# A change to a kernel

A Trainium2 kernel in raw Bass. Each change is traced through the code before it is run; then its result is given, and at the end why.

## The inputs

From the reference program:

~~~python
kernel_name = 'mk_metaformer_d2_conv_nchw512_r4_e0ccdc'
~~~

The reference program's inputs, by name, type and shape:

~~~text
x: float32 [16, 128, 24, 24]
L0_conv_codebook: float32 [1024]
L0_conv_bias: float32 [128]
L0_ffn_Wg: float32 [128, 8]
L0_ffn_W1: float32 [8, 128, 512]
L0_ffn_W2: float32 [8, 512, 128]
L1_conv_bias: float32 [128]
L1_conv_up_filter: float32 [12]
L1_conv_down_filter: float32 [12]
L1_ffn_router_w: float32 [128, 8]
L1_ffn_w1: float32 [8, 128, 256]
L1_ffn_w2: float32 [8, 256, 128]
L1_ffn_w3: float32 [8, 128, 256]
~~~

## The kernel

This version passes the check below. Parts that the changes do not touch are left out, as marked.

~~~python
from contextlib import ExitStack, contextmanager
import numpy as np
import concourse.bass as bass
from concourse import mybir
F32 = mybir.dt.float32
F32R = mybir.dt.float32r
BF16 = mybir.dt.bfloat16
I32 = mybir.dt.int32
U32 = mybir.dt.uint32
ALU = mybir.AluOpType
ACT = mybir.ActivationFunctionType
AX = mybir.AxisListType
P = 128
IMAGES, SIDE = 16, 24
PIXELS = SIDE * SIDE
TOKENS = IMAGES * PIXELS
TILES = TOKENS // P
EXPERTS = 8
FF = 512
BLOCKS = 2 * TILES + EXPERTS
TABLE = BLOCKS + 8
REGION = TOKENS + P
SPARE = TABLE - 2 * TILES
PAY = 132
DEST, WEIGHT = P, P + 1
NORM_STEPS, PICK_STEPS, PLACE_STEPS = 3, 5, 4
CGS, CIN = 5, 26
CP = CGS * SIDE
# ... lines 29 to 32 left out
NW = SIDE * IMAGES
KLEN = TAPS * CP
WRING, NRING = 4, 3
ROWS = 5
TPX = ROWS * SIDE
QT = 5
IG = 4
IMAGE_GROUPS = IMAGES // IG
GROUPS = IMAGE_GROUPS * QT
NC = IG * P
CHOICES = 2 * IG
# ... lines 44 to 47 left out
PPX = 2 * UP
N_UP = 2 * ROWS + 4
N_DOWN = 2 * ROWS
GAIN = float(np.sqrt(2.0))
# ... lines 52 to 60 left out
def pixels(q):
    return (ROWS if q < QT - 1 else SIDE - ROWS * (QT - 1)) * SIDE
# ... lines 63 to 65 left out
def need(eng, sem, value, beat=None):
    if isinstance(value, int) and value <= 0:
        return
    eng.wait_ge(sem, value)
    if beat is not None:
        eng.sem_inc(beat, 1)
# ... lines 72 to 85 left out
class Chain:
    def __init__(self, eng, sem, base=0):
        self.eng, self.sem, self.base, self.n = eng, sem, base, 0
    def after(self, ins, beat=None):
        ins.then_inc(self.sem, 1)
        self.n += 1
        need(self.eng, self.sem, self.base + self.n, beat)
def conv0_phase(nc, io, r, xs, x):
    with ExitStack() as ctx:
        sb = lambda n, s, d=F32: ctx.enter_context(nc.sbuf_tensor(n, s, d))
        sem = ctx.enter_context(stage_semaphores(nc, ""))
        cen = sb("c0_cen", [P, NW, CIN])
        part, rstd = sb("c0_part", [P, NW]), sb("c0_rstd", [P, NW])
# ... lines 99 to 106 left out
        ps = [ctx.enter_context(nc.psum_tensor(f"c0_acc{i}", [P, 512], F32)) for i in range(4)]
# ... lines 108 to 110 left out
        (cleared, ones_set, summed, mean_ready, centred, squared, var_summed, var_ready, var_eps, std_ready, inverted, rstd_ready,
         before_ready) = (sem("c0_" + n) for n in ("cleared", "ones", "summed", "mean", "centred", "squared", "var_summed", "var",
# ... lines 113 to 119 left out
        def _(sp):
# ... lines 121 to 129 left out
        def _(pool):
            nc.gpsimd.memset(sq[LAST_P:CP, :, LAST_CIN:CIN], 0.0).then_inc(cleared, 1)
            pool.wait_ge(cleared, 1)
            nc.gpsimd.memset(nrm[:, :, :, 0:HALO, :].rearrange("p s g w t -> p (s g) w t"), 0.0).then_inc(cleared, 1)
            nc.gpsimd.memset(nrm[:, :, :, HALO + SIDE:, :].rearrange("p s g w t -> p (s g) w t"), 0.0).then_inc(cleared, 1)
            nc.gpsimd.memset(r.ones[:], 1.0).then_inc(ones_set, 1)
            pool.wait_ge(cleared, 3)
            pool.wait_ge(ones_set, 1)
            pool.wait_ge(rstd_ready, 1)
            for i in range(CIN):
                if i >= NRING:
                    pool.wait_ge(split_ready, i - NRING + 1)
                nc.gpsimd.tensor_tensor(nrm[0:CP, i % NRING, :, HALO:HALO + SIDE, :].rearrange("p g w t -> p g (w t)"),
                                        cen[0:CP, :, i].rearrange("p (g n) -> p g n", g=IMAGE_GROUPS),
                                        rstd[0:CP, :].rearrange("p (g n) -> p g n", g=IMAGE_GROUPS), ALU.mult).then_inc(normed, 1)
        @block.scalar
        def _(act):
# ... lines 147 to 153 left out
            act.dma_start(r.blank[:].rearrange("p e c -> p (e c)"), io["blank"]).then_inc(route_consts, 16)
            act.dma_start(xs[EXPERTS * REGION:, :], io["blank_rows"]).then_inc(blank_in, 16)
# ... lines 156 to 160 left out
            def high_w(i):
# ... lines 162 to 164 left out
                nc.scalar.activation(wh[0:CP, i % 2], wring[0:CP, i % WRING], ACT.Copy).then_inc(wh_ready, 1)
            def high_x(i):
                act.wait_ge(normed, i + 1)
                nc.scalar.activation(ph[0:CP, i % 2], nrm[0:CP, i % NRING], ACT.Copy).then_inc(ph_ready, 1)
            def scale_out(i):
                act.wait_ge(acc_ready, i + 1)
                acc = ps[i % 4][0:CP, 0:NW].rearrange("p (a b t) -> p a b t", b=2, t=IG)
                for odd in range(2):
                    ins = nc.scalar.activation(acc[:, :, odd, :], acc[:, :, odd, :], ACT.Identity, bias=bias[0:CP, i:i + 1],
                                               scale=osign[0:CP, (i + odd) % 2:(i + odd) % 2 + 1])
                ins.then_inc(scaled, 1)
# ... lines 176 to 178 left out
            nc.scalar.activation(rstd[0:CP], rstd[0:CP], ACT.Sqrt).then_inc(std_ready, 1)
            for i in range(2):
                high_w(i)
            act.wait_ge(cleared, 3)
# ... lines 183 to 193 left out
        def _(pe):
# ... lines 195 to 199 left out
            def variance(q):
                pe.wait_ge(var_summed, q + 1)
                nc.tensor.matmul(ps_stat[q][0:CP, Q:2 * Q], mean_w[0:CP], part[0:CP, quarter(q)], start=True, stop=True
                                 ).then_inc(var_ready, 1)
# ... lines 204 to 209 left out
            for i in range(CIN):
# ... lines 211 to 215 left out
                for n in range(3 * TAPS):
                    kw, (w, v) = n // 3, parts[n % 3]
                    ins = nc.tensor.matmul(ps[i % 4][0:CP, 0:NW], w[0:CP, h, kw * CP:(kw + 1) * CP], v[0:CP, h, :, kw:kw + SIDE, :].rearrange("p g w t -> p g (w t)"),
                                           start=n == 0, stop=n == 3 * TAPS - 1)
                ins.then_inc(acc_ready, 1)
        @block.vector
        def _(dve):
            def add_up(q):
                dve.wait_ge(x_in[q], 16)
                nc.vector.tensor_reduce(part[0:CP, quarter(q)], x[0:CP, quarter(q), :], AX.X, ALU.add).then_inc(summed, 1)
# ... lines 226 to 230 left out
            def sum_squares(q):
                if q == 0:
                    dve.wait_ge(cleared, 1)
                dve.wait_ge(squared, q + 1)
                nc.vector.tensor_reduce(part[0:CP, quarter(q)], sq[0:CP, quarter(q), :], AX.X, ALU.add).then_inc(var_summed, 1)
            def add_eps(q):
                dve.wait_ge(var_ready, q + 1)
# ... lines 238 to 246 left out
            def add_out(i):
                dve.wait_ge(scaled, i + 1)
                nc.vector.tensor_tensor(x[0:CP, :, i], ps[i % 4][0:CP, 0:NW], x[0:CP, :, i], ALU.add).then_inc(acc_free, 1)
# ... lines 250 to 268 left out
            dve.wait_ge(std_ready, 1)
            nc.vector.reciprocal(rstd[0:CP], rstd[0:CP]).then_inc(inverted, 1)
            dve.wait_ge(inverted, 1)
            nc.vector.tensor_tensor(rstd[0:CP], rstd[0:CP], check[0:CP], ALU.mult).then_inc(rstd_ready, 1)
# ... lines 273 to 285 left out
class Routing:
    def __init__(self, nc, ctx):
        sb = lambda n, s, d=F32: ctx.enter_context(nc.sbuf_tensor(n, s, d))
        self.x = sb("x", [P, GROUPS, IG, P])
        self.ident = sb("ident", [P, P])
        self.before = sb("before", [P, P], BF16)
        self.ones = sb("ones", [P, P], BF16)
        self.blank = sb("blank", [P, EXPERTS, PAY])
# ... lines 294 to 300 stand in the diff
        self.gl = sb("gl", [P, N_UP * PPX], F32R)
        self.down = sb("down", [P, N_DOWN * TPX])
class ExpertWeights:
    def __init__(self, nc, ctx, layer):
        sb = lambda n, d=F32: ctx.enter_context(nc.sbuf_tensor(f"{n}_{layer}", [P, EXPERTS * FF], d))
        self.w1h, self.w1l, self.w2 = sb("w1h", F32R), sb("w1l", F32R), sb("w2")
        self.w1f = self.w1l[:].bitcast(F32)
def weights_load(wt, eng, io, layer, w_in):
    k2 = FF // P if layer == 0 else FF // P // 2
# ... lines 310 to 320 stand in the diff
def norm_measure(m, dve, ig, q, x):
    nc, px, g = m.nc, pixels(q), QT * ig + q
    ch = Chain(dve, m.chain, NORM_STEPS * g)
    for t in range(IG):
        ins = nc.vector.bn_stats(m.stats[0:px, t, :], x[:, t, :])
    ch.after(ins, m.beat)
# ... lines 327 to 348 stand in the diff
                                     ).then_inc(m.shifted, 1)
def norm_apply_by_act(m, act, ig, q, out, x):
    px = pixels(q)
    need(act, m.shifted, QT * ig + q + 1, m.act_beat)
    for t in range(IG):
        ins = m.nc.scalar.activation(out[:, t, :], x[:, t, :], ACT.Identity, bias=m.shift[0:px, t:t + 1],
                                     scale=m.rstd[0:px, t:t + 1])
    ins.then_inc(m.applied, 1)
class Router:
    def __init__(self, nc, ctx, sem, r, layer, xs, one_table=True):
# ... lines 359 to 380 stand in the diff
         self.tail_ready, self.tails, self.cleared, self.dve_beat) = (
            sem(f"route_{n}") for n in ("chain", "pool_beat", "xn", "turned", "xnt", "logits", "picked", "gap", "exp",
                             "rank", "slot", "counted", "tail", "tails", "cleared", "dve_beat"))
# ... lines 384 to 407 stand in the diff
    px = pixels(q)
    need(act, ro.norm.applied, QT * ig + q + 1)
    ro.nc.scalar.activation(ro.xn[0:px, q, 1, :, 0:P], ro.xn[0:px, q, 0, :, 0:P], ACT.Copy).then_inc(ro.xn_ready, 1)
def route_turn(ro, pe, ig, q):
    px, g = pixels(q), QT * ig + q
    need(pe, ro.norm.applied, g + 1)
    need(pe, ro.xnt_ready, g)
    for t in range(IG):
        ins = ro.nc.tensor.transpose(ro.ps_t[:, t * P:t * P + px], ro.xn[0:px, q, 0, t, 0:P], ro.r.ident[0:px, 0:px])
    ins.then_inc(ro.turned, 1)
def route_copy_turned(ro, act, ig, q):
    px, g = pixels(q), QT * ig + q
# ... lines 420 to 423 left out
def route_logits(ro, pe, ig, q):
    px, g = pixels(q), QT * ig + q
    need(pe, ro.xnt_ready, g + 1)
    need(pe, ro.picked_ready, g)
    for t in range(IG):
        ins = ro.nc.tensor.matmul(ro.ps_l[0:px, t * EXPERTS:(t + 1) * EXPERTS], ro.xnt[:, t, 0:px],
                                    ro.r.wg[:, ro.layer, :], start=True, stop=True)
    ins.then_inc(ro.logits_ready, 1)
def route_pick(ro, dve, ig, q):
    nc, px, g = ro.nc, pixels(q), QT * ig + q
    ch = Chain(dve, ro.chain, (PICK_STEPS + PLACE_STEPS) * g)
    need(dve, ro.logits_ready, g + 1, ro.dve_beat)
    cols = lambda t: ro.ps_l[0:px, t * EXPERTS:(t + 1) * EXPERTS]
    for t in range(IG):
        ins = nc.vector.max(ro.top[0:px, t, :], cols(t))
# ... lines 439 to 449 stand in the diff
def route_exponent(ro, act, ig, q):
    px, g = pixels(q), QT * ig + q
    need(act, ro.gap_ready, g + 1)
    ro.nc.scalar.activation(ro.ex[0:px], ro.gap[0:px], ACT.Exp).then_inc(ro.exp_ready, 1)
def route_ranks(ro, pe, ig, q, tb=None):
    nc, px, g = ro.nc, pixels(q), QT * ig + q
    need(pe, ro.picked_ready, g + 1)
    if tb is not None and isinstance(ig, int) and (ig, q) == FIRST_REST:
        nc.tensor.matmul(ro.ps_rank[:, IG * EXPERTS:(IG + 1) * EXPERTS], ro.r.ones[:], ro.earlier[:], start=True, stop=True
                         ).then_inc(tb.part_counted, 1)
    out = lambda t: ro.ps_rank[0:px, t * EXPERTS:IG * EXPERTS]
    nc.tensor.matmul(out(0), ro.r.before[0:px, 0:px], ro.picked[0:px].rearrange("p t e -> p (t e)"), start=True, stop=False)
# ... lines 462 to 466 left out
def route_place(ro, dve, ig, q):
    nc, px, g = ro.nc, pixels(q), QT * ig + q
    ch = Chain(dve, ro.chain, (PICK_STEPS + PLACE_STEPS) * g + PICK_STEPS)
# ... lines 470 to 476 left out
    rank = ro.rank[0:px].rearrange("p (t e) -> p t e", e=EXPERTS).unsqueeze(2).to_broadcast([px, IG, 2, EXPERTS])
# ... lines 478 to 483 left out
def route_scatter(ro, pool, ig, q):
    px, g = pixels(q), QT * ig + q
    need(pool, ro.xn_ready, g + 1, ro.pool_beat)
    need(pool, ro.slot_ready, g + 1, ro.pool_beat)
    for t in range(IG):
        for k in range(2):
            c = 2 * t + k
            ro.nc.gpsimd.indirect_dma_start(ro.xs, bass.IndirectOffsetOnAxis(ap=ro.slot[0:px, q, c:c + 1], axis=0),
                                              ro.xn[0:px, q, k, t, :], None).then_inc(ro.scattered[q], 16)
def route_count_all(ro, pe):
    pe.wait_ge(ro.chain, (PICK_STEPS + PLACE_STEPS) * GROUPS)
    ro.nc.tensor.matmul(ro.ps_rank[:, 0:EXPERTS], ro.r.ones[:], ro.earlier[:], start=True, stop=True
                          ).then_inc(ro.counted, 1)
def route_make_table(ro, dve):
    nc, r = ro.nc, ro.r
    ch = Chain(dve, ro.chain, (PICK_STEPS + PLACE_STEPS) * GROUPS)
    dve.wait_ge(ro.counted, 1)
    ch.after(nc.vector.tensor_copy(ro.count[:], ro.ps_rank[:, 0:EXPERTS]))
    nc.vector.tensor_tensor(ro.tail_i[:], ro.count[0:1], r.region[0:1, 0:EXPERTS], ALU.add).then_inc(ro.tail_ready, 1)
# ... lines 503 to 528 left out
class Tables:
# ... lines 530 to 533 left out
    def __init__(self, nc, ctx, sem, ro, r, room):
        sb = lambda n, s, d=F32: ctx.enter_context(nc.sbuf_tensor(f"tables_{n}", s, d))
        self.nc, self.ro, self.r = nc, ro, r
        n, m = self.PART, self.TABLE_END
        self.part = (sb("wide", [1, n, EXPERTS], BF16), *(sb(k, [1, n])[:] for k in ("expert", "pack", "past", "past_e")))
        cut = lambda at, size: room[:, at:at + size]
        self.rest = (cut(0, m * EXPERTS).rearrange("p (t e) -> p t e", e=EXPERTS),
                     *(cut(m * (EXPERTS + k), m) for k in range(4)))
        self.below, self.sums = sb("below", [1, EXPERTS, EXPERTS]), sb("sums", [1, EXPERTS, EXPERTS])
        self.n_i, self.n, self.upto = sb("n_i", [1, EXPERTS], I32), sb("n", [1, EXPERTS]), sb("upto", [1, EXPERTS])
        self.done = sb("done", [1, EXPERTS + 1])
        self.chain, self.part_ready, self.rest_ready, self.part_counted = (
            sem("table_" + k) for k in ("chain", "part", "rest", "part_counted"))
        self.steps = 0
def tables_chain(tb, dve):
    ch = Chain(dve, tb.chain, tb.steps)
# ... lines 550 to 560 left out
def tables_passed(tb, dve, ch, scratch, size, at):
    wide, expert, _, _, past_e = scratch
# ... lines 563 to 566 left out
def tables_rows(tb, dve, ch, scratch, size, first, n, begin, ready):
    nc, (wide, _, _, past, past_e) = tb.nc, scratch
# ... lines 569 to 575 left out
    nc.vector.tensor_scalar(tb.r.table[:, 0, first:first + size], past[:, 0:size], float(P), None, ALU.mult).then_inc(ready, 1)
def tables_pack(tb, dve, ch, scratch, size, first, ready):
    nc, (_, expert, pack, _, _) = tb.nc, scratch
# ... lines 579 to 584 left out
    nc.vector.tensor_copy(tb.r.table[:, 1, first:first + n], pack[:, 0:n]).then_inc(ready, 1)
def tables_part(tb, dve, step):
    nc, ro, ch = tb.nc, tb.ro, tables_chain(tb, dve)
# ... lines 588 to 605 left out
def tables_rest(tb, dve, step):
    nc, ro, r, ch = tb.nc, tb.ro, tb.r, tables_chain(tb, dve)
    if step == 0:
        need(dve, ro.counted, 1)
        ch.after(nc.vector.tensor_copy(ro.count[0:1], ro.ps_rank[0:1, 0:EXPERTS]))
        nc.vector.tensor_tensor(ro.tail_i[:], ro.count[0:1], r.region[0:1, 0:EXPERTS], ALU.add).then_inc(ro.tail_ready, 1)
# ... lines 612 to 626 left out
def route_store_tail(ro, sp, e):
# ... lines 628 to 630 left out
    sp.dma_start(ro.xs[bass.ds(end, P), :], ro.r.blank[:, e, :]).then_inc(ro.tails, 16)
def route_finish(ro, pool):
    for q in range(QT):
        pool.wait_ge(ro.scattered[q], 16 * CHOICES * IMAGE_GROUPS)
def route0_phase(nc, io, r, wt, xs, c0_x, x1d):
    with ExitStack() as ctx:
        sem = ctx.enter_context(stage_semaphores(nc, "r0_"))
        ro = Router(nc, ctx, sem, r, 0, xs)
# ... lines 639 to 649 left out
        def _(sp):
            store_x(sp, 0)
            def load(ig, q):
                if q == 0:
                    sp.wait_ge(x_out[ig], 16)
                if ig:
                    sp.wait_ge(ro.norm.applied, QT * (ig - 1) + q + 1)
# ... lines 657 to 674 left out
        @block.scalar
        def _(act):
            act.wait_ge(x_out[0], 16)
            for ig in range(1, IMAGE_GROUPS):
                store_x(act, ig)
# ... lines 680 to 687 stand in the diff
            route_exponent(ro, act, *LAST)
            act.wait_ge(w_in, 32)
            nc.scalar.activation(wt.w1h[:], wt.w1f, ACT.Copy).then_inc(w_split, 1)
            act.wait_ge(g_ready, 1)
            nc.scalar.activation(r.gh[:], fa[:], ACT.Copy).then_inc(gh_ready, 1)
        @block.gpsimd
        def _(pool):
# ... lines 695 to 698 left out
        def _(pe):
# ... lines 700 to 709 left out
        def _(dve):
            def step(ig, q):
                last = before(ig, q)
                need(dve, x_in[q], 16 * CGS * (ig + 1), ro.norm.beat)
                norm_measure(ro.norm, dve, ig, q, r.x[0:pixels(q), bass.ds(QT * ig + q, 1)].rearrange("p a t c -> p (a t) c"))
# ... lines 715 to 721 stand in the diff
            route_pick(ro, dve, *LAST)
            dve.wait_ge(factors_in, 64)
            nc.vector.scalar_tensor_tensor(fa[:], fa[:], 4.0, fb[:], ALU.mult, ALU.mult).then_inc(g_ready, 1)
            route_place(ro, dve, *LAST)
            route_make_table(ro, dve)
            nc.vector.tensor_tensor(r.down[:], r.down[:], down_b[:], ALU.mult)
            dve.wait_ge(gh_ready, 1)
            nc.vector.tensor_tensor(r.gl[:], fa[:], r.gh[:].bitcast(F32), ALU.subtract)
            dve.wait_ge(w_split, 1)
            nc.vector.tensor_tensor(wt.w1l[:], wt.w1f, wt.w1h[:].bitcast(F32), ALU.subtract)
class Experts:
    U, AHEAD = 8, 7
    STEPS = BLOCKS // U
    def __init__(self, nc, sem, r, wt, layer, xs, ys, sbuf, psum, turn_b=None):
        self.nc, self.r, self.wt, self.layer, self.xs, self.ys, self.turn_b = nc, r, wt, layer, xs, ys, turn_b
        self.chunks = FF // P if layer == 0 else FF // P // 2
        self.hid = self.chunks * P
        self.xg, self.dest, self.weight, self.xh, self.xl, self.gate, self.h, self.ht, self.y = sbuf
        self.ps_x, self.ps_h, self.ps_ht, self.ps_y = psum
        self.x_in = [sem(f"x_in{s}") for s in range(self.U)]
        self.stored = [sem(f"stored{s}") for s in range(self.U)]
        (self.x_turned, self.x_split, self.h_ready, self.gated, self.hid_ready, self.h_turned, self.ht_ready, self.y_done,
         self.y_ready, self.hi_done, self.pool_beat) = (
            sem(n) for n in ("x_turned", "x_split", "h_ready", "gated", "hid_ready", "h_turned", "ht_ready", "y_done",
                             "y_ready", "hi_done", "pool_beat"))
# ... lines 747 to 763 left out
def experts_load(ex, sp, second_part=None, besides=None):
    U, AHEAD = ex.U, ex.AHEAD
    row = lambda b: sp.value_load(ex.r.table[0:1, 0, bass.ds(b, 1)], min_val=0, max_val=EXPERTS * REGION + (SPARE - 1) * P)
    def load(b, slot, again):
# ... lines 768 to 770 left out
        sp.dma_start(ex.xg[:, slot, :], ex.xs[bass.ds(start, P), :]).then_inc(ex.x_in[slot], 16)
# ... lines 772 to 781 left out
def experts_scatter(ex, pool):
    U = ex.U
# ... lines 784 to 786 left out
        ex.nc.gpsimd.indirect_dma_start(ex.ys, bass.IndirectOffsetOnAxis(ap=ex.dest[:, s:s + 1], axis=0),
                                        ex.y[:, s, :], None).then_inc(ex.stored[s], 16)
# ... lines 789 to 791 left out
def experts_multiply(ex, pe, second_part=None, room=None, before_steps=None):
# ... lines 793 to 799 left out
    def turn_x(b, s, turn_no, early):
# ... lines 801 to 805 left out
        nc.tensor.transpose(ex.ps_x[s % 2][:, 0:P], ex.xg[:, s % U, 0:P], r.ident[:]).then_inc(x_turned, 1)
# ... lines 807 to 817 left out
    def turn_h(b, s, early):
# ... lines 819 to 823 left out
        for c in range(chunks):
            ins = nc.tensor.transpose(ex.ps_ht[s % 2][:, c * P:(c + 1) * P], ex.h[:, s % 2, c * P:(c + 1) * P], r.ident[:])
        ins.then_inc(h_turned, 1)
    def second_product(b, s, w, early):
# ... lines 828 to 832 left out
        for c in range(chunks):
            ins = nc.tensor.matmul(ex.ps_y[s % 2][:, 0:P], ex.ht[:, s % 2, c * P:(c + 1) * P],
                                   wt.w2[:, bass.ds(w + c * P, P)], start=c == 0, stop=c == chunks - 1)
        ins.then_inc(y_done, 1)
# ... lines 837 to 872 left out
def experts_activate(ex, act):
    nc, U, layer = ex.nc, ex.U, ex.layer
# ... lines 875 to 885 left out
    def answer(b, s):
        act.wait_ge(ex.y_done, b + 1)
        nc.scalar.activation(ex.y[:, s % U, :], ex.ps_y[s % 2][:, 0:P], ACT.Copy,
                             scale=ex.weight[:, s % U:s % U + 1]).then_inc(ex.y_ready, 1)
    activate(0, 0, True)
    activate(1, 1, True)
    def step(it, s, first):
        b = U * it + s
        if not (first and s == 0):
# ... lines 895 to 898 left out
def experts_split(ex, dve, besides=None):
    nc, U, layer, hid = ex.nc, ex.U, ex.layer, ex.hid
    def split(b, s, turn_no, early):
        dve.wait_ge(ex.x_turned, b + 1)
        if not early:
            dve.wait_ge(ex.h_ready, b - 1)
# ... lines 905 to 911 stand in the diff
        nc.vector.tensor_tensor(ex.xl[:, i, :], ex.ps_x[i][:, 0:P], ex.xh[:, i, :].bitcast(F32), ALU.subtract
                                ).then_inc(ex.x_split, 1)
    def gate_product(b, s, early):
        dve.wait_ge(ex.gated, b + 1)
# ... lines 916 to 918 left out
        nc.vector.tensor_tensor(ex.h[:, i, :], ex.gate[:, i, :], ex.ps_h[i][:, hid:2 * hid], ALU.mult
# ... lines 920 to 923 left out
    if layer:
# ... lines 925 to 939 left out
def expert0_phase(nc, r, wt, xs, ys):
    with ExitStack() as ctx:
        sb = lambda n, s, d=F32: ctx.enter_context(nc.sbuf_tensor(f"e0_{n}", s, d))
        sem = ctx.enter_context(stage_semaphores(nc, "e0_"))
        ps = lambda n: [ctx.enter_context(nc.psum_tensor(f"e0_ps_{n}{i}", [P, 512], F32)) for i in range(2)]
        U = Experts.U
        sbuf = (sb("xg", [P, U, PAY]), sb("dest", [P, U], I32), sb("weight", [P, U]), sb("xh", [P, 2, P], F32R),
                sb("xl", [P, 2, P], F32R), None, sb("h", [P, 2, FF]), sb("ht", [P, 2, FF]), sb("y", [P, U, P]))
        ex = Experts(nc, sem, r, wt, 0, xs, ys, sbuf, (ps("x"), ps("h"), ps("ht"), ps("y")))
        block = ctx.enter_context(nc.Block())
        @block.sync
        def _(sp):
            experts_load(ex, sp)
        @block.gpsimd
        def _(pool):
            experts_scatter(ex, pool)
        @block.tensor
        def _(pe):
            experts_multiply(ex, pe)
        @block.scalar
        def _(act):
            experts_activate(ex, act)
        @block.vector
        def _(dve):
            experts_split(ex, dve)
class Answers:
    def __init__(self, nc, ctx, sem, r, ys, ring):
        self.nc, self.r, self.ring = nc, r, ring
        self.places = ys[0:ANSWERS].rearrange("(g p n) c -> p g (n c)", p=TPX, n=CHOICES)
        self.y = ctx.enter_context(nc.sbuf_tensor(f"answers_{ring}", [P, ring, IG, 2, P], F32))
        self.y_in = [sem(f"y_in{i}") for i in range(ring)]
        self.half, self.added, self.beat = sem("half"), sem("added"), sem("add_beat")
def answers_load(an, sp, ig, q):
    px, s = pixels(q), q % an.ring
    need(sp, an.added, QT * ig + last_user(q, an.ring, QT) + 1)
    sp.dma_start(an.y[0:px, s].rearrange("p t k c -> p (t k c)"),
                 an.places[0:px, bass.ds(QT * ig + q, 1), :].rearrange("p a n -> p (a n)")).then_inc(an.y_in[s], 16)
def answers_add(an, eng, vector, ig, q):
    px, s, g = pixels(q), q % an.ring, QT * ig + q
    per_turn = len(range(s, QT, an.ring))
    x = an.r.x[0:px, bass.ds(g, 1)].rearrange("p a t c -> p (a t) c")
    need(eng, an.y_in[s], 16 * (per_turn * ig + q // an.ring + 1), an.beat)
    vector.tensor_tensor(x, x, an.y[0:px, s, :, 0, :], ALU.add).then_inc(an.half, 1)
    need(eng, an.half, g + 1, an.beat)
    vector.tensor_tensor(x, x, an.y[0:px, s, :, 1, :], ALU.add).then_inc(an.added, 1)
def conv1_expert1_phase(nc, io, r, wt, xs, ys):
    with ExitStack() as ctx:
# ... lines 987 to 993 stand in the diff
        xf = sb("xf", [P, 2, NC])
# ... lines 995 to 1000 stand in the diff
        (xf_clear, bias_in, bias_high, bias_split, xh_ready, xl_ready, y_raw, y_copied, y_leaky, y_clip, down_done,
         z_added, w_in, w_high, w_low) = (
            sem(n) for n in ("xf_clear", "bias_in", "bias_high", "bias_split", "xh", "xl", "y_raw", "y_copied", "y_leaky", "y_clip",
                             "down_done", "z_added", "w_in", "w_high", "w_low"))
# ... lines 1005 to 1010 left out
        after = lambda n: [s + n for s in DOWN]
        U = Experts.U
        hid = FF // 2
        room = c[:].rearrange("p r n -> p (r n)")
# ... lines 1015 to 1022 left out
        ex = Experts(nc, sem, r, wt, 1, xs, ys, sbuf, ([ps_z[2], ro.ps_t], ps_y, ps_z[0:2], [ro.ps_l, ro.ps_rank]),
# ... lines 1024 to 1045 left out
        def _(sp):
            sp.wait_ge(xf_clear, 1)
            for i in range(2):
                sp.dma_start(xf[TPX:TPX + 1, i], io["bias1"]).then_inc(bias_in, 16)
# ... lines 1050 to 1058 left out
            for q in range(QT):
                sp.wait_ge(ro.scattered[q], 16 * CHOICES * (FIRST_REST[0] + (1 if q < FIRST_REST[1] else 0)))
# ... lines 1061 to 1064 left out
            def second_part():
                sp.wait_ge(tb.rest_ready, 2)
                sp.wait_ge(ro.tails, 16 * EXPERTS)
                for q in range(QT):
                    sp.wait_ge(ro.scattered[q], 16 * CHOICES * ALL)
            experts_load(ex, sp, second_part, tails)
        @block.gpsimd
        def _(pool):
            nc.gpsimd.memset(xf[:], 0.0).then_inc(xf_clear, 1)
            def add(ig, q):
# ... lines 1075 to 1090 left out
        def _(pe):
            def three(out, wcols, k, mv_h, mv_l, start, stop):
                for n, (w, v) in enumerate(((r.gl, mv_h), (r.gh, mv_l), (r.gh, mv_h))):
                    ins = nc.tensor.matmul(out, w[0:k, wcols], v, start=start and n == 0, stop=stop and n == 2)
                return ins
            def up(ig, p):
# ... lines 1097 to 1105 left out
                for j, (m, k, q) in enumerate(parts):
                    ins = three(ps_y[p % 2][0:PPX, :], up_w(m), k, xh[0:k, q, :], xl[0:k, q, :], j == 0, j == len(parts) - 1)
                ins.then_inc(y_raw, 1)
            def down(ig, p):
                need(pe, y_clip, BATCHES * ig + p // 2 + 1)
                t, rho = divmod(p, ROWS)
                for q, m in ((t - 1, ROWS + rho), (t, rho)):
# ... lines 1113 to 1117 left out
                    ins = nc.tensor.matmul(ps_z[q % 3][0:rows, :], r.down[0:PPX, m * TPX:m * TPX + rows], c[0:PPX, p % R, :],
                                           start=p == ROWS * q, stop=p == last_pair(q))
                ins.then_inc(down_done, 1)
# ... lines 1121 to 1133 left out
            def room(what, s):
# ... lines 1135 to 1146 left out
            experts_multiply(ex, pe, lambda: pe.wait_ge(tb.rest_ready, 2), room, lambda: route_count_all(ro, pe))
        @block.scalar
        def _(act):
            act.wait_ge(bias_in, 32)
            for q in range(QT):
                ins = nc.scalar.activation(xh[:, q], xf[:, 0], ACT.Copy)
            ins.then_inc(bias_high, 1)
# ... lines 1154 to 1160 left out
            def high_x(ig, q):
# ... lines 1162 to 1164 left out
                nc.scalar.activation(xh[0:px, q], xf[0:px, q % 2], ACT.Copy).then_inc(xh_ready, 1)
            def copy_y(ig, p):
                need(act, y_raw, PAIRS * ig + p + 1)
                need(act, y_leaky, BATCHES * ig + last_user(p // 2, ARING, BATCHES) + 1)
                nc.scalar.activation(a[0:PPX, p // 2 % ARING, p % 2, :], ps_y[p % 2][0:PPX, :], ACT.Copy).then_inc(y_copied, 1)
            def step(it, n):
# ... lines 1171 to 1174 left out
                for ig, q in due(it, n, ROOT):
                    norm_root(lnc, act, ig, q)
                for ig, q in due(it, n, after(2)):
                    norm_root(ro.norm, act, ig, q)
                for ig, q in due(it, n, after(4)):
                    route_copy_rows(ro, act, ig, q)
                for ig, q in due(it, n, after(5)):
                    route_copy_turned(ro, act, ig, q)
# ... lines 1183 to 1189 stand in the diff
                if e is not None:
                    act.wait_ge(w_in, 32)
                    nc.scalar.activation(wt.w1h[:, e * FF:(e + 1) * FF], wt.w1f[:, e * FF:(e + 1) * FF], ACT.Copy).then_inc(w_high, 1)
            turns(act, step)
            act.wait_ge(down_done, PAIRS * ALL)
            experts_activate(ex, act)
        @block.vector
        def _(dve):
            tables_prepare(tb, dve)
            dve.wait_ge(bias_high, 1)
            for q in range(QT):
                ins = nc.vector.tensor_tensor(xl[:, q], xf[:, 0], xh[:, q].bitcast(F32), ALU.subtract)
            ins.then_inc(bias_split, 1)
# ... lines 1203 to 1211 left out
            def leaky(ig, b):
                i, clamp, ps = BATCHES * ig + b, 256.0 / GAIN, batch_of(b)
# ... lines 1214 to 1217 left out
                nc.vector.scalar_tensor_tensor(out, raw, 0.2, raw, ALU.mult, ALU.max).then_inc(y_leaky, 1)
                need(dve, y_leaky, i + 1)
                nc.vector.tensor_scalar(out, out, clamp, -clamp, ALU.min, ALU.max).then_inc(y_clip, 1)
            def sum_z(ig, q):
                px, g = pixels(q), QT * ig + q
                need(dve, down_done, PAIRS * ig + last_pair(q) + 1)
                x = r.x[0:px, bass.ds(g, 1)].rearrange("p a t c -> p (a t c)")
                nc.vector.scalar_tensor_tensor(x, ps_z[q % 3][0:px, :], GAIN, x, ALU.mult, ALU.add).then_inc(z_added, 1)
                need(dve, z_added, g + 1, ro.norm.beat)
                norm_measure(ro.norm, dve, ig, q, r.x[0:px, bass.ds(g, 1)].rearrange("p a t c -> p (a t) c"))
            def step(it, n):
                for ig, p in pair(it, n):
                    if p == batch_of(p // 2)[-1]:
                        leaky(ig, p // 2)
                for ig, q in due(it, n, SCALE):
                    norm_scale(lnc, dve, ig, q)
                    norm_shift(lnc, dve, ig, q)
# ... lines 1235 to 1241 stand in the diff
                    measure(ig, q)
                for ig, q in due(it, n, after(1)):
                    sum_z(ig, q)
                for ig, q in due(it, n, after(7)):
# ... lines 1246 to 1249 left out
                if e is not None:
                    dve.wait_ge(w_high, e + 1)
                    cols = slice(e * FF, (e + 1) * FF)
                    nc.vector.tensor_tensor(wt.w1l[:, cols], wt.w1f[:, cols], wt.w1h[:, cols].bitcast(F32), ALU.subtract).then_inc(w_low, 1)
                if table_at(it, n) is not None:
# ... lines 1255 to 1259 left out
def combine_phase(nc, r, ys, out):
    with ExitStack() as ctx:
        sem = ctx.enter_context(stage_semaphores(nc, "m_"))
# ... lines 1263 to 1266 left out
        def _(sp):
            groups(sp, lambda ig, q: answers_load(an, sp, ig, q))
        @block.vector
        def _(dve):
            groups(dve, lambda ig, q: answers_add(an, dve, nc.vector, ig, q))
        @block.scalar
        def _(act):
# ... lines 1274 to 1278 left out
            act.wait_ge(stored, 16 * GROUPS)
def host_layouts(a):
    f32 = np.float32
    x = np.asarray(a["x"])
    io = {}
# ... lines 1284 to 1303 left out
    col = np.arange(NW) // IG % SIDE
    io["check"] = (1.0 - 2.0 * ((row[:, None] + col) % 2)).astype(f32)
    sgn = 1.0 - 2.0 * (row % 2)
    io["osign"] = np.stack([-sgn, sgn], 1).astype(f32)
# ... lines 1308 to 1310 left out
    io["w2_0"] = np.asarray(a["L0_ffn_W2"]).reshape(EXPERTS, 4, P, P).transpose(2, 0, 1, 3)
    io["w1_1"] = np.concatenate([np.asarray(a["L1_ffn_w1"]), np.asarray(a["L1_ffn_w3"])], 2).transpose(1, 0, 2)
    io["w2_1"] = np.asarray(a["L1_ffn_w2"]).reshape(EXPERTS, 2, P, P).transpose(2, 0, 1, 3)
    p = np.arange(P)
    io["ident"] = np.eye(P, dtype=f32)
    io["before"] = (p[:, None] < p[None, :]).astype(f32)
# ... lines 1317 to 1327 stand in the diff
    pix = (np.arange(P) < TPX)[:, None]
    fa, fb = np.zeros((P, N_UP, PPX), f32), np.zeros((P, N_UP, PPX), f32)
    mats = [(s, r, s == 1) for s in range(2) for r in range(ROWS)] + [(0, r, True) for r in range(4)]
    for m, (s, r, with_bias) in enumerate(mats):
        d = (ROWS if s == 0 else 0) + r - h[:, None]
# ... lines 1333 to 1335 left out
        if with_bias:
            fa[TPX, m], fb[TPX, m] = 1.0, 0.25
    io["up_a"], io["up_b"] = fa, fb
    e, j = np.arange(P) // UP, np.arange(P) % UP
# ... lines 1340 to 1370 left out
    io = {k[3:]: nc.dram_tensor(k, v.shape, mybir.dt.from_np(v.dtype), kind="ExternalInput").ap() for k, v in arrays.items()}
# ... lines 1372 to 1375 left out
~~~

## The check

Each version is built for the chip and then run in the instruction-level simulator with its race detector on. The run must end, and the outputs must be finite and agree with the reference within bounds. A version can fail by a data race, a semaphore race, a deadlock, NaN or inf, wrong values, a read of memory that it has not written, or a refusal by the build. The simulator fills memory that was never written with NaN and refuses most reads of bytes that still belong to an earlier tile.

## Change 1, to the kernel above

~~~diff
--- before.py
+++ after.py
@@ -294,7 +294,7 @@
         self.iota8 = sb("iota8", [P, CHOICES, EXPERTS])
         self.region = sb("region", [P, IG * EXPERTS])
         self.block_no = sb("block_no", [1, TABLE])
-        self.dest = sb("dest", [P, GROUPS, CHOICES], I32)
+        self.dest = sb("dest", [P, GROUPS, CHOICES])
         self.wg = sb("wg", [P, 2, EXPERTS])
         self.table = sb("table", [1, 2, TABLE], I32)
         self.gh = sb("gh", [P, N_UP * PPX], F32R)
@@ -310,11 +310,18 @@
     eng.dma_start(wt.w1f, io[f"w1_{layer}"].rearrange("p e f -> p (e f)")).then_inc(w_in, 16)
     eng.dma_start(wt.w2[:].rearrange("p (e k) -> p e k", e=EXPERTS)[:, :, 0:k2 * P],
                   io[f"w2_{layer}"].rearrange("p e c d -> p e (c d)")).then_inc(w_in, 16)
+class Small:
+    def __init__(self, bank, first):
+        self.bank, self.at = bank, first
+    def __call__(self, cols):
+        self.at += cols
+        return self.bank[:, self.at - cols:self.at]
 class Norm:
-    def __init__(self, nc, ctx, sem, name, eps):
+    def __init__(self, nc, ctx, sem, name, eps, small):
         sb = lambda n, s: ctx.enter_context(nc.sbuf_tensor(f"{name}_{n}", s, F32))
         self.nc, self.eps = nc, eps
-        self.stats, self.mv = sb("stats", [P, IG, 6]), sb("mv", [P, IG, 2])
+        self.stats = sb("stats", [P, IG, 6])
+        self.mv, self.std = small(IG * 2).rearrange("p (t s) -> p t s", s=2), small(IG)
         self.rstd, self.shift = sb("rstd", [P, IG]), sb("shift", [P, IG])
         self.chain, self.beat = sem(f"{name}_chain"), sem(f"{name}_beat")
         self.var_ready, self.std_ready, self.shifted, self.act_beat, self.applied = (sem(f"{name}_{n}") for n in ("var", "std", "shift", "act_beat", "applied"))
@@ -327,22 +334,16 @@
     for t in range(IG):
         ins = nc.vector.bn_aggr(m.mv[0:px, t, :], m.stats[0:px, t, :])
     ch.after(ins)
-    nc.vector.tensor_scalar(m.rstd[0:px], m.mv[0:px, :, 1], m.eps, None, ALU.add).then_inc(m.var_ready, 1)
+    nc.vector.tensor_scalar(m.std[0:px], m.mv[0:px, :, 1], m.eps, None, ALU.add).then_inc(m.var_ready, 1)
 def norm_root(m, act, ig, q):
     px = pixels(q)
     need(act, m.var_ready, QT * ig + q + 1)
-    m.nc.scalar.activation(m.rstd[0:px], m.rstd[0:px], ACT.Sqrt).then_inc(m.std_ready, 1)
+    m.nc.scalar.activation(m.std[0:px], m.std[0:px], ACT.Sqrt).then_inc(m.std_ready, 1)
 def norm_scale(m, dve, ig, q):
     nc, px, g = m.nc, pixels(q), QT * ig + q
     ch = Chain(dve, m.chain, NORM_STEPS * g + 2)
     need(dve, m.std_ready, g + 1)
-    ch.after(nc.vector.reciprocal(m.rstd[0:px], m.rstd[0:px]))
-def norm_apply(m, dve, ig, q, out, x):
-    px = pixels(q)
-    for t in range(IG):
-        ins = m.nc.vector.tensor_scalar(out[:, t, :], x[:, t, :], m.mv[0:px, t, 0:1], m.rstd[0:px, t:t + 1],
-                                           ALU.subtract, ALU.mult)
-    ins.then_inc(m.applied, 1)
+    ch.after(nc.vector.reciprocal(m.rstd[0:px], m.std[0:px]))
 def norm_shift(m, dve, ig, q):
     px = pixels(q)
     m.nc.vector.scalar_tensor_tensor(m.shift[0:px], m.mv[0:px, :, 0], -1.0, m.rstd[0:px], ALU.mult, ALU.mult
@@ -359,22 +360,24 @@
         sb = lambda n, s, d=F32: ctx.enter_context(nc.sbuf_tensor(f"r{layer}_{n}", s, d))
         ps = lambda n: ctx.enter_context(nc.psum_tensor(f"r{layer}_ps_{n}", [P, 512], F32))
         self.nc, self.r, self.layer, self.xs = nc, r, layer, xs
-        self.norm = Norm(nc, ctx, sem, f"ln{layer}", 1e-5)
+        self.ps_t, self.ps_l, self.ps_rank = ps("t"), ps("l"), ps("rank")
+        small = Small(self.ps_l, P)
+        self.norm = Norm(nc, ctx, sem, f"ln{layer}", 1e-5, small)
         self.xn = sb("xn", [P, QT, 2, IG, PAY])
         self.xnt = sb("xnt", [P, IG, P])
-        self.top, self.top_at = sb("top", [P, IG, 8]), sb("top_at", [P, IG, 8], U32)
-        self.gap, self.ex, self.den = sb("gap", [P, IG]), sb("ex", [P, IG]), sb("den", [P, IG])
-        self.onehot, self.picked = sb("onehot", [P, IG, 2, EXPERTS]), sb("picked", [P, IG, EXPERTS], BF16)
-        self.earlier = sb("earlier", [P, EXPERTS], BF16)
-        self.group_sum = sb("group_sum", [P, EXPERTS])
-        self.rank, self.prod = sb("rank", [P, IG * EXPERTS]), sb("prod", [P, IG, 2, EXPERTS])
-        self.slot_f, self.slot = sb("slot_f", [P, CHOICES]), sb("slot", [P, QT, CHOICES], I32)
+        eights = lambda: small(IG * 8).rearrange("p (t e) -> p t e", e=8)
+        pairs = lambda: small(CHOICES * EXPERTS).rearrange("p (t k e) -> p t k e", k=2, e=EXPERTS)
+        self.top, self.top_at = sb("top", [P, IG, 8]), eights().bitcast(U32)
+        self.gap, self.ex, self.den = small(IG), small(IG), small(IG)
+        self.onehot, self.prod = sb("onehot", [P, IG, 2, EXPERTS]), pairs()
+        self.picked, self.earlier = sb("picked", [P, IG, EXPERTS], BF16), sb("earlier", [P, EXPERTS], BF16)
+        self.group_sum, self.rank, self.slot_f = small(EXPERTS), small(IG * EXPERTS), small(CHOICES)
+        self.slot = sb("slot", [P, QT, CHOICES], I32)
         self.count, self.tail_i = sb("count", [P, EXPERTS]), sb("tail_i", [1, EXPERTS], I32)
         if one_table:
             self.nblk_i, self.nblk, self.upto = sb("nblk_i", [P, EXPERTS], I32), sb("nblk", [P, EXPERTS]), sb("upto", [P, EXPERTS])
             self.passed = sb("passed", [1, TABLE, EXPERTS])
             self.t_e, self.t_prev, self.t_j, self.t_f = (sb(f"tab{i}", [1, TABLE]) for i in range(4))
-        self.ps_t, self.ps_l, self.ps_rank = ps("t"), ps("l"), ps("rank")
         self.scattered = [sem(f"scattered{q}") for q in range(QT)]
         (self.chain, self.pool_beat, self.xn_ready, self.turned, self.xnt_ready, self.logits_ready,
          self.picked_ready, self.gap_ready, self.exp_ready, self.rank_ready, self.slot_ready, self.counted,
@@ -384,24 +387,16 @@
 def route_clear(ro, pool):
     ro.nc.gpsimd.memset(ro.xn[:], 0.0).then_inc(ro.cleared, 1)
     ro.nc.gpsimd.memset(ro.earlier[:], 0.0).then_inc(ro.cleared, 1)
-def route_dest(ro, dve, ig, q):
-    px = pixels(q)
-    if isinstance(ig, int) and ig == 0 and q == 0:
-        dve.wait_ge(ro.cleared, 2)
-    need(dve, ro.scattered[q], 16 * CHOICES * ig)
-    ro.nc.vector.tensor_copy(
-        ro.xn[0:px, q, :, :, DEST].bitcast(I32),
-        ro.r.dest[0:px, bass.ds(QT * ig + q, 1), :].rearrange("p a (t k) -> p k (a t)", k=2))
-def route_normalise(ro, dve, ig, q):
-    px = pixels(q)
-    route_dest(ro, dve, ig, q)
-    norm_apply(ro.norm, dve, ig, q, ro.xn[0:px, q, 0, :, 0:P],
-                    ro.r.x[0:px, bass.ds(QT * ig + q, 1)].rearrange("p a t c -> p (a t) c"))
-def route_normalise_by_act(ro, act, ig, q):
+def route_dest(ro, act, ig, q):
     px = pixels(q)
     if isinstance(ig, int) and ig == 0 and q == 0:
         act.wait_ge(ro.cleared, 2)
     need(act, ro.scattered[q], 16 * CHOICES * ig)
+    ro.nc.scalar.activation(
+        ro.xn[0:px, q, :, :, DEST],
+        ro.r.dest[0:px, bass.ds(QT * ig + q, 1), :].rearrange("p a (t k) -> p k (a t)", k=2), ACT.Copy)
+def route_normalise(ro, act, ig, q):
+    px = pixels(q)
     norm_apply_by_act(ro.norm, act, ig, q, ro.xn[0:px, q, 0, :, 0:P],
                       ro.r.x[0:px, bass.ds(QT * ig + q, 1)].rearrange("p a t c -> p (a t) c"))
 def route_copy_rows(ro, act, ig, q):
@@ -439,11 +434,15 @@
     ch.after(ins, ro.dve_beat)
     for t in range(IG):
         ins = nc.vector.max_index(ro.top_at[0:px, t, :], ro.top[0:px, t, :], cols(t))
-    nc.vector.tensor_tensor(ro.gap[0:px], ro.top[0:px, :, 1], ro.top[0:px, :, 0], ALU.subtract).then_inc(ro.gap_ready, 1)
+    for t in range(IG):
+        less = nc.vector.tensor_scalar(ro.gap[0:px, t:t + 1], ro.top[0:px, t, 1:2], ro.top[0:px, t, 0:1], None, ALU.subtract)
+    less.then_inc(ro.gap_ready, 1)
     ch.after(ins)
     ch.after(nc.vector.tensor_tensor(ro.onehot[0:px], ro.r.iota8[0:px].rearrange("p (t k) e -> p t k e", k=2),
                                      ro.top_at[0:px, :, 0:2].unsqueeze(3).to_broadcast([px, IG, 2, EXPERTS]), ALU.is_equal))
-    ch.after(nc.vector.tensor_tensor(ro.picked[0:px], ro.onehot[0:px, :, 0, :], ro.onehot[0:px, :, 1, :], ALU.add))
+    with nc.allow_low_precision(reason="a sum of two flags is 0 or 1"):
+        flags = nc.vector.tensor_reduce(ro.picked[0:px], ro.onehot[0:px].rearrange("p t k e -> p t e k"), AX.X, ALU.add)
+    ch.after(flags)
     dve.sem_inc(ro.picked_ready, 1)
     nc.vector.tensor_reduce(ro.group_sum[0:px], ro.picked[0:px].rearrange("p t e -> p e t"), AX.X, ALU.add
                             ).then_inc(ro.chain, 1)
@@ -680,8 +679,10 @@
             def step(ig, q):
                 last = before(ig, q)
                 norm_root(ro.norm, act, ig, q)
+                route_dest(ro, act, ig, q)
                 if last:
                     route_exponent(ro, act, *last)
+                route_normalise(ro, act, ig, q)
                 route_copy_rows(ro, act, ig, q)
                 route_copy_turned(ro, act, ig, q)
             groups(act, step)
@@ -715,7 +716,7 @@
                 if last:
                     route_pick(ro, dve, *last)
                 norm_scale(ro.norm, dve, ig, q)
-                route_normalise(ro, dve, ig, q)
+                norm_shift(ro.norm, dve, ig, q)
                 if last:
                     route_place(ro, dve, *last)
             groups(dve, step)
@@ -905,7 +906,7 @@
         i, slot = s % 2, s % U
         if not isinstance(turn_no, int) or turn_no:
             dve.wait_ge(ex.stored[slot], 16 * turn_no)
-        nc.vector.tensor_copy(ex.dest[:, slot:slot + 1], ex.xg[:, slot, DEST:DEST + 1].bitcast(I32))
+        nc.vector.tensor_copy(ex.dest[:, slot:slot + 1], ex.xg[:, slot, DEST:DEST + 1])
         nc.vector.tensor_copy(ex.weight[:, slot:slot + 1], ex.xg[:, slot, WEIGHT:WEIGHT + 1])
         nc.vector.tensor_copy(ex.xh[:, i, :], ex.ps_x[i][:, 0:P]).then_inc(ex.hi_done, 1)
         dve.wait_ge(ex.hi_done, b + 1)
@@ -987,7 +988,6 @@
         sb = lambda n, s, d=F32: ctx.enter_context(nc.sbuf_tensor(f"c1_{n}", s, d))
         sem = ctx.enter_context(stage_semaphores(nc, "c1_"))
         an = Answers(nc, ctx, sem, r, ys, 2)
-        lnc = Norm(nc, ctx, sem, "lnc", 1e-6)
         R, ARING = 10, 3
         BATCHES = (PAIRS + 1) // 2
         batch_of = lambda b: range(2 * b, min(2 * b + 2, PAIRS))
@@ -995,6 +995,7 @@
         xh, xl = sb("xh", [P, QT, NC], F32R), sb("xl", [P, QT, NC], F32R)
         a, c = sb("a", [P, ARING, 2, NC]), sb("c", [P, R, NC])
         ro = Router(nc, ctx, sem, r, 1, xs, one_table=False)
+        lnc = Norm(nc, ctx, sem, "lnc", 1e-6, Small(ro.ps_rank, P))
         tb = Tables(nc, ctx, sem, ro, r, a[0:1].rearrange("p b t n -> p (b t n)"))
         ps_y = [ctx.enter_context(nc.psum_tensor(f"c1_py{i}", [P, 512], F32)) for i in range(2)]
         ps_z = [ctx.enter_context(nc.psum_tensor(f"c1_pz{i}", [P, 512], F32)) for i in range(3)]
@@ -1183,7 +1184,8 @@
                 for ig, q in due(it, n, SCALE):
                     normalise(ig, q)
                 for ig, q in due(it, n, after(3)):
-                    route_normalise_by_act(ro, act, ig, q)
+                    route_dest(ro, act, ig, q)
+                    route_normalise(ro, act, ig, q)
                 for ig, q in due(it, n, after(8)):
                     route_exponent(ro, act, ig, q)
                 e = split_at(it, n)
@@ -1235,7 +1237,6 @@
                 for ig, q in due(it, n, after(3)):
                     norm_scale(ro.norm, dve, ig, q)
                     norm_shift(ro.norm, dve, ig, q)
-                    route_dest(ro, dve, ig, q)
                 for ig, q in due(it, n, SPLIT):
                     low_x(ig, q)
                 for ig, q in due(it, n, MEASURE):
@@ -1317,11 +1318,11 @@
     io["iota8"] = np.broadcast_to(np.arange(EXPERTS, dtype=f32), (P, IG, 2, EXPERTS)).reshape(P, CHOICES * EXPERTS)
     io["region"] = np.broadcast_to(np.arange(EXPERTS, dtype=f32) * REGION, (P, IG, EXPERTS)).reshape(P, IG * EXPERTS)
     io["block_no"] = np.arange(TABLE, dtype=f32).reshape(1, TABLE)
-    io["dest"] = (np.arange(GROUPS)[:, None] * TPX * CHOICES + p[:, None, None] * CHOICES + np.arange(CHOICES)).astype(np.int32)
-    blank = np.zeros((EXPERTS + SPARE, P, PAY), np.int32)
+    io["dest"] = (np.arange(GROUPS)[:, None] * TPX * CHOICES + p[:, None, None] * CHOICES + np.arange(CHOICES)).astype(f32)
+    blank = np.zeros((EXPERTS + SPARE, P, PAY), f32)
     blank[:, :, DEST] = ANSWERS + np.arange((EXPERTS + SPARE) * P).reshape(EXPERTS + SPARE, P)
-    io["blank"] = blank[:EXPERTS].transpose(1, 0, 2).reshape(P, EXPERTS * PAY).view(np.float32)
-    io["blank_rows"] = blank[EXPERTS:].reshape(SPARE * P, PAY).view(np.float32)
+    io["blank"] = blank[:EXPERTS].transpose(1, 0, 2).reshape(P, EXPERTS * PAY)
+    io["blank_rows"] = blank[EXPERTS:].reshape(SPARE * P, PAY)
     fu, fd = np.asarray(a["L1_conv_up_filter"]), np.asarray(a["L1_conv_down_filter"])
     h, w = np.arange(P) // SIDE, np.arange(P) % SIDE
     e, j = np.arange(PPX) // UP, np.arange(PPX) % UP
~~~

### Trace

1. The hunks, in order.
- `Routing.dest` goes from I32 to F32.
- New `Small` hands out column ranges of a PSUM tensor. `Norm.mv` and a new `std` come from it; `rstd`, `shift`, `stats` stay in SBUF.
- `norm_measure`, `norm_root`, `norm_scale` go through `std`; `norm_apply` (VectorE) is removed.
- `Router`: `Small(self.ps_l, P)` supplies `mv`, `std`, `top_at`, `gap`, `ex`, `den`, `prod`, `group_sum`, `rank`, `slot_f`.
- `route_dest` moves to ScalarE; `route_normalise` is now the ScalarE version, without waits of its own on `cleared` and `scattered`.
- `route_pick`: `gap` by four `tensor_scalar`; `picked` by a bf16 `tensor_reduce`.
- `route0_phase`: ScalarE gains `route_dest` and `route_normalise`; VectorE runs `norm_shift`.
- `experts_split`: the DEST copy loses its bitcast.
- `conv1_expert1_phase`: `lnc` takes `Small(ro.ps_rank, P)`; `route_dest` moves to ScalarE.
- Host: `dest`, `blank`, `blank_rows` become f32 values.

2. Layout. `ps_l` is [128, 512] fp32, 2 KiB per partition, one bank. From column 128: `mv` 128-135, `std` 136-139, `top_at` 140-171, `gap` 172-175, `ex` 176-179, `den` 180-183, `prod` 184-247, `group_sum` 248-255, `rank` 256-287, `slot_f` 288-295. All lie below 512 and clear of the logits at 0-31. In `ps_rank`, `lnc.mv` is 128-135 and `lnc.std` 136-139, clear of ranks at 0-39. The expert phase writes `ps_y[...][:, 0:P]`, columns 0-127, which stops one column short of the first small tile.

3. Operand legality. Every PSUM write is F32 or U32, four bytes. PSUM tensor inputs per VectorE instruction: `norm_shift` reads `mv` (PSUM) and `rstd` (SBUF), one; the `is_equal` reads `iota8` (SBUF) and `top_at`, one; `max_index` reads `top` (SBUF) and `cols(t)`, one; the `gap` loop reads SBUF only. GpSimd and DMA touch `slot`, `xn`, `earlier`, all still SBUF. The matmuls read `picked` and `earlier`, SBUF. Most of `route_place` (lines 470-476, 478-483) is left out, so its operand pairs among `den`, `rank`, `prod`, `slot_f` cannot be counted. The bf16 reduce sits inside `allow_low_precision`, and 0 or 1 is exact in bf16.

4. The destination index. `dest` values reach 19·960 + 127·8 + 7 = 19263; blank values are `ANSWERS` plus at most 23·128 + 127 (SPARE = 160 − 144 = 16, so 24 blocks). All are far below 2^24, so fp32 carries them exactly through ACT.Copy and the F32-to-I32 `tensor_copy` into `ex.dest`. Host, SBUF tile and reader agree on the dtype.

5. Removed waits. `route_dest` on ScalarE keeps `act.wait_ge(ro.cleared, 2)` and `need(act, ro.scattered[q], 16 * CHOICES * ig)` (128 at ig=1, 384 at ig=3), and both call sites place it before `route_normalise`. The Trainium skill, PSUM page, states that the ScalarE queue is strict FIFO, so these waits also stand before the write of `xn[..., 0, :, 0:P]`. The DEST write carries no increment; `route_scatter` waits on `xn_ready`, incremented by the later `route_copy_rows` on that same queue. `shifted` and `applied` each gain one per group, and `need(act, m.shifted, QT * ig + q + 1, ...)` matches the new `norm_shift`. `NORM_STEPS` stays 3: `bn_stats`, `bn_aggr`, reciprocal.

6. Accumulation bits. `route_logits` and `route_ranks` start with `start=True`, which clears bits and leaves data, so the small tiles keep their values. The ranks group accumulates only into columns 0-31, which no engine write touches.

7. Who shares the `ps_l` bank? Before the change only TensorE (logits) and VectorE (`route_pick`) did, ordered by `logits_ready` and `picked_ready`. Now ScalarE touches it in `norm_root` and `route_exponent`, and VectorE in `norm_measure`, `norm_scale`, `norm_shift`, `route_place`. The Trainium skill, PSUM page, states that two engines on one bank and quadrant at once collide even on disjoint columns, reads included. With px = 120 (96 at q=4) every access covers quadrants 0-2.

8. Group g=0 in `route0_phase`. VectorE writes `mv`, `std`, increments `var_ready` to 1; ScalarE waits for 1, runs Sqrt, increments `std_ready`; VectorE has no `last`, so it waits in `norm_scale`. This group is serial. ScalarE then applies, `applied` = 1, TensorE transposes, and `route_logits(0)` waits on `xnt_ready >= 1` and `picked_ready >= 0` (skipped).

9. Group g=1, TensorE against VectorE. After `norm_shift(0)` VectorE enters `step(0, 1)`, waits for `x_in[1] >= 16 * CGS` = 80 and otherwise only on its own `chain`, and runs `bn_aggr` into columns 128-135 and the eps add into 136-139. Is either ordered with the logits matmul of g=0 into columns 0-31? VectorE first waits on `logits_ready >= 1` inside `route_pick`, after both writes. `route_logits` waits on `xnt_ready`, which hangs on `applied` = 1 and so on `norm_shift(0)`, nothing later. The calling order on TensorE (lines 700-709) is left out. The printed waits give no edge in either direction.

10. Group g=1, ScalarE against VectorE; this rests on printed lines only. VectorE increments `var_ready` to 2 and goes straight to `route_pick(ro, dve, *last)`, which waits on `logits_ready >= 1` and reads `cols(t)`, then writes `top_at` and `gap`. ScalarE, on `var_ready >= 2`, runs `activation(m.std[0:px], m.std[0:px], ACT.Sqrt)`, reading and writing the same bank. Does `logits_ready` = 1 imply that Sqrt is done? It follows `xnt_ready` = 1 from `route_copy_turned(0)`, which precedes `norm_root(1)` on ScalarE, so it says nothing of Sqrt. VectorE waits for `std_ready >= 2` only in `norm_scale`, after the pick. ScalarE waits for nothing from the pick before Sqrt. The two are unordered in one bank.

11. A second pair in that step. `less.then_inc(ro.gap_ready, 1)` releases `route_exponent`, which reads `gap` and writes `ex`. VectorE continues with the `is_equal` reading `top_at` and the reduce writing `group_sum`, then `norm_scale` reading `std`; none waits on `exp_ready`. The pattern repeats at a middle group (g=10: `var_ready` 11, `logits_ready` 10) and at g=19; after the loop `route_pick(LAST)` and `route_exponent(LAST)` pair up again.

12. The later phase. `lnc.std` sits in `ps_rank`, written by TensorE in `route_ranks` and touched by ScalarE in `norm_root(lnc, ...)`; `route_ranks` waits only on `picked_ready`. The schedule `due` is left out, and this phase comes after the finding.

13. Weighing. Layout, dtypes, index values and semaphore counts hold. The left-out `route_place` lines give no printed ground for a refusal at build. The first fault is the missing order on the `ps_l` bank at g=1 of `route0_phase`: ScalarE's Sqrt against VectorE's pick, the exponent against the rest of the pick, and VectorE's `mv` writes against the logits matmul. These gaps exist on every schedule and in every group from 1 on, ahead of any wrong value. The forecast is a PSUM bank conflict reported as a data race.

Verdict before the run: it fails with a data race (chance of passing: 7 in 100).

### Result

The version failed with a data race.

~~~text
PsumBankConflict: PSUM bank conflict (core 0): PE WRITE(r0_ps_l) and the earlier DVE WRITE(r0_ps_l) both use PSUM bank 1, partitions 0-31, and nothing orders them: the earlier instruction is DVE instruction #117 and engine PE is only synchronized with DVE instructions through #108.
Prior Instruction I-2388 : DVE TensorScalarPtr wait:S[r0_ln0_chain]>=5 out=[dt.float32@r0_ps_l_set+136:[[512, 120], [1, 4]]] in=[dt.float32@r0_ps_l_set+129:[[512, 120], [2, 4]], 0.00001] op0=AluOpType.add reverse0=False op1=AluOpType.bypass reverse1=False apply_transpose=False is_tensor_scalar_addr=False is_scalar_tensor_tensor=False is_tensor_tensor_scan=False negate_second_output=False  update:S[r0_ln0_var]++1
Current Instruction I-2156 :  PE Matmult wait:S[r0_route_xnt]>=1 out=[dt.float32@r0_ps_l_set:[[512, 120], [1, 8]]] in=[dt.float32@wg_set:[[16, 128], [1, 8]], dt.float32@r0_xnt_set:[[512, 128], [1, 120]]] start_tensor_calc=True stop_tensor_calc=True tile_size=(128, 128) tile_position=(0, 0) 
~~~

## Why change 1 failed

Another version passed the same check. Against the failing version:

~~~diff
--- before.py
+++ after.py
@@ -311,13 +311,20 @@
     eng.dma_start(wt.w2[:].rearrange("p (e k) -> p e k", e=EXPERTS)[:, :, 0:k2 * P],
                   io[f"w2_{layer}"].rearrange("p e c d -> p e (c d)")).then_inc(w_in, 16)
 class Small:
-    def __init__(self, bank, first):
-        self.bank, self.at = bank, first
-    def __call__(self, cols):
-        self.at += cols
-        return self.bank[:, self.at - cols:self.at]
+    def __init__(self, nc, ctx, name, in_psum):
+        self.nc, self.ctx, self.name, self.in_psum = nc, ctx, name, in_psum
+    def of(self, user):
+        name = f"{self.name}_{user}"
+        room = self.ctx.enter_context(self.nc.psum_tensor(name, [P, 512], F32) if self.in_psum
+                                      else self.nc.sbuf_tensor(name, [P, 256], F32))
+        at = [0]
+        def cut(cols):
+            at[0] += cols
+            return room[:, at[0] - cols:at[0]]
+        return cut
 class Norm:
     def __init__(self, nc, ctx, sem, name, eps, small):
+        small = small.of("norm")
         sb = lambda n, s: ctx.enter_context(nc.sbuf_tensor(f"{name}_{n}", s, F32))
         self.nc, self.eps = nc, eps
         self.stats = sb("stats", [P, IG, 6])
@@ -360,24 +367,25 @@
         sb = lambda n, s, d=F32: ctx.enter_context(nc.sbuf_tensor(f"r{layer}_{n}", s, d))
         ps = lambda n: ctx.enter_context(nc.psum_tensor(f"r{layer}_ps_{n}", [P, 512], F32))
         self.nc, self.r, self.layer, self.xs = nc, r, layer, xs
-        self.ps_t, self.ps_l, self.ps_rank = ps("t"), ps("l"), ps("rank")
-        small = Small(self.ps_l, P)
+        small = Small(nc, ctx, f"r{layer}_small", one_table)
         self.norm = Norm(nc, ctx, sem, f"ln{layer}", 1e-5, small)
+        own, weight = small.of("dve"), small.of("weight")
         self.xn = sb("xn", [P, QT, 2, IG, PAY])
         self.xnt = sb("xnt", [P, IG, P])
-        eights = lambda: small(IG * 8).rearrange("p (t e) -> p t e", e=8)
-        pairs = lambda: small(CHOICES * EXPERTS).rearrange("p (t k e) -> p t k e", k=2, e=EXPERTS)
+        eights = lambda: own(IG * 8).rearrange("p (t e) -> p t e", e=8)
+        pairs = lambda: own(CHOICES * EXPERTS).rearrange("p (t k e) -> p t k e", k=2, e=EXPERTS)
         self.top, self.top_at = sb("top", [P, IG, 8]), eights().bitcast(U32)
-        self.gap, self.ex, self.den = small(IG), small(IG), small(IG)
+        self.gap, self.ex, self.den = weight(IG), weight(IG), weight(IG)
         self.onehot, self.prod = sb("onehot", [P, IG, 2, EXPERTS]), pairs()
         self.picked, self.earlier = sb("picked", [P, IG, EXPERTS], BF16), sb("earlier", [P, EXPERTS], BF16)
-        self.group_sum, self.rank, self.slot_f = small(EXPERTS), small(IG * EXPERTS), small(CHOICES)
+        self.group_sum, self.rank, self.slot_f = own(EXPERTS), own(IG * EXPERTS), own(CHOICES)
         self.slot = sb("slot", [P, QT, CHOICES], I32)
         self.count, self.tail_i = sb("count", [P, EXPERTS]), sb("tail_i", [1, EXPERTS], I32)
         if one_table:
             self.nblk_i, self.nblk, self.upto = sb("nblk_i", [P, EXPERTS], I32), sb("nblk", [P, EXPERTS]), sb("upto", [P, EXPERTS])
             self.passed = sb("passed", [1, TABLE, EXPERTS])
             self.t_e, self.t_prev, self.t_j, self.t_f = (sb(f"tab{i}", [1, TABLE]) for i in range(4))
+        self.ps_t, self.ps_l, self.ps_rank = ps("t"), ps("l"), ps("rank")
         self.scattered = [sem(f"scattered{q}") for q in range(QT)]
         (self.chain, self.pool_beat, self.xn_ready, self.turned, self.xnt_ready, self.logits_ready,
          self.picked_ready, self.gap_ready, self.exp_ready, self.rank_ready, self.slot_ready, self.counted,
@@ -988,6 +996,7 @@
         sb = lambda n, s, d=F32: ctx.enter_context(nc.sbuf_tensor(f"c1_{n}", s, d))
         sem = ctx.enter_context(stage_semaphores(nc, "c1_"))
         an = Answers(nc, ctx, sem, r, ys, 2)
+        lnc = Norm(nc, ctx, sem, "lnc", 1e-6, Small(nc, ctx, "lnc_small", False))
         R, ARING = 10, 3
         BATCHES = (PAIRS + 1) // 2
         batch_of = lambda b: range(2 * b, min(2 * b + 2, PAIRS))
@@ -995,7 +1004,6 @@
         xh, xl = sb("xh", [P, QT, NC], F32R), sb("xl", [P, QT, NC], F32R)
         a, c = sb("a", [P, ARING, 2, NC]), sb("c", [P, R, NC])
         ro = Router(nc, ctx, sem, r, 1, xs, one_table=False)
-        lnc = Norm(nc, ctx, sem, "lnc", 1e-6, Small(ro.ps_rank, P))
         tb = Tables(nc, ctx, sem, ro, r, a[0:1].rearrange("p b t n -> p (b t n)"))
         ps_y = [ctx.enter_context(nc.psum_tensor(f"c1_py{i}", [P, 512], F32)) for i in range(2)]
         ps_z = [ctx.enter_context(nc.psum_tensor(f"c1_pz{i}", [P, 512], F32)) for i in range(3)]
~~~

`small = Small(self.ps_l, P)` places `mv` (columns 128-135) and `std` (136-139) in the bank that `route_logits` writes. The Trainium skill, PSUM page, gives the rule: two engines on one bank and quadrant at once collide, even on disjoint columns. The checker wants an order for such a pair.

I-2388 is the eps add of `norm_measure`, `tensor_scalar(m.std[0:px], m.mv[0:px, :, 1], m.eps, ...)`. Its wait `r0_ln0_chain>=5` is 3·1 + 2, so group 1. I-2156 is the first logits matmul of group 0, waiting on `r0_route_xnt>=1`. That count descends from `applied` 1 and `shifted` 1, so TensorE is ordered only after VectorE's group-0 work (#108, likely `norm_shift`). VectorE meets `logits_ready` only in `route_pick`, after the eps add (#117). Before the change `mv` and `rstd` were SBUF tensors, and `logits_ready` with `picked_ready` covered the bank.

The repair cures it. `of` allocates a separate tensor for "norm", "dve" and "weight", PSUM in layer 0 and SBUF in layer 1 and for `lnc`. This also separates the trace's other pairs (Sqrt against the pick, exponent against `top_at`), and `lnc` leaves `ps_rank`.

On a chip an overlap would raise `PSUM_COLLISION` and mostly drop the VectorE write, per that page (not run).

The trace in hindsight. Step 9 decided it: it set the group-1 `bn_aggr` and eps add against the group-0 logits matmul and found no edge either way, which is the pair reported. It noted that TensorE's calling order was left out; the message settles that doubt, since it reports PE synchronized with DVE only through #108. Step 7 is loose in two places. Its list of the bank's earlier users holds for layer 0 only: in layer 1 `ro.ps_l` is also the experts' `ps_y[0]`, which ScalarE reads in `answer`. An access with px = 120 also reaches quadrant 3. Step 13 listed this conflict last of three, although it was met first, and named the `mv` writes where the message names the `std` write. The ScalarE pairs of steps 10 and 11 stay unconfirmed (not run). The operand count of `route_place` in step 3 and the later phase in step 12 rested on left-out lines; the version built, so the doubt about a refusal at build is closed. The run stopped in `route0_phase`, so step 12 stays unconfirmed.

To carry over. When small tiles move into spare columns of a PSUM bank that a matmul writes, list every engine that touches the bank and find a wait for each pair across neighbouring loop trips. Disjoint columns give no protection between two engines within one bank and quadrant.
